# A change to a kernel

A Trainium2 kernel in Tile for eight cores. Each change is traced through the code before it is run; then its result is given, and at the end why.

## The reference

~~~python
import numpy as np
import jax
import jax.numpy as jnp
def _softmax(x, axis=-1):
    return jax.nn.softmax(x, axis=axis)
def _gelu(x):
    return jax.nn.gelu(x, approximate=True)
def _silu(x):
    return jax.nn.silu(x)
def _sigmoid(x):
    return jax.nn.sigmoid(x)
def _layernorm(x, axis=-1, eps=1e-05):
    m = jnp.mean(x, axis=axis, keepdims=True)
    v = jnp.var(x, axis=axis, keepdims=True)
    return (x - m) / jnp.sqrt(v + eps)
def _scatter_add(tgt, idx, src, axis=0):
    return tgt.at[idx].add(src)
def _segment_sum(src, seg, n):
    return jax.ops.segment_sum(src, seg, n)
kernel_name = 'mk_cond_resid_d2_seqx_r8_08b205'
def setup_float32(seed: int=0):
    np.random.seed(seed)
    _w = jnp.asarray
    def _rec_inputs():
        import jax
        import jax.numpy as jnp
        _rk = jax.random.key(0)
        x = -0.0003929 + 0.9999 * jax.random.normal(jax.random.fold_in(_rk, 1), (128, 32, 256), jnp.float32)
        _lenS = 32 - jax.random.randint(jax.random.fold_in(_rk, 7), (128,), 0, max(1, 32 // 4) + 1, jnp.int32)
        _lenS2 = 32 - jax.random.randint(jax.random.fold_in(_rk, 8), (128,), 0, max(1, 32 // 4) + 1, jnp.int32)
        cond_2048 = 0.00782532 + 1.00527 * jax.random.normal(jax.random.fold_in(_rk, 11), (128, 256), jnp.float32)
        return (x, cond_2048)
    x, cond_2048 = _rec_inputs()
    def _L0_cond_setup():
        import jax, jax.numpy as jnp
        import numpy as np
        HEADS = 16
        EPS = 1e-06
        def _rms_norm(x, g):
            xf = x.astype(jnp.float32)
            y = xf * jax.lax.rsqrt(jnp.mean(xf * xf, axis=-1, keepdims=True) + EPS)
            return y.astype(x.dtype) * g
        key = jax.random.key(0)
        ks = jax.random.split(key, 6)
        b, n, dim, emb_dim = (4, 256, 256, 256)
        d_head = dim // HEADS
        return {'x': jax.random.normal(ks[0], (b, n, dim), jnp.float32), 'emb': jax.random.normal(ks[1], (b, 1, emb_dim), jnp.float32), 'W_emb': jax.random.normal(ks[2], (emb_dim, 2 * dim), jnp.float32) * emb_dim ** (-0.5), 'b_emb': jnp.zeros((2 * dim,), jnp.float32), 'g_norm': jnp.ones((dim,), jnp.float32), 'W_qkv': jax.random.normal(ks[3], (dim, 3 * dim), jnp.float32) * dim ** (-0.5), 'g_q': jnp.ones((d_head,), jnp.float32), 'g_k': jnp.ones((d_head,), jnp.float32), 'W_out': jax.random.normal(ks[4], (dim, dim), jnp.float32) * dim ** (-0.5)}
    _L0_cond_all = _L0_cond_setup()
    _L0_cond_in = {k: v for k, v in _L0_cond_all.items() if k in ('W_emb', 'b_emb', 'g_norm', 'W_qkv', 'g_q', 'g_k', 'W_out')}
    del _L0_cond_all
    def _L1_cond_setup():
        import jax, jax.numpy as jnp
        import numpy as np
        B, T, D = (16, 128, 256)
        key = jax.random.key(0)
        k0, k1, k2, k3 = jax.random.split(key, 4)
        scale = 1.0 / np.sqrt(D)
        return {'initial_state': jax.random.normal(k0, (B, D), jnp.float32), 'inputs': jax.random.normal(k1, (B, T, D), jnp.float32), 'W_ih': jax.random.normal(k2, (D, 3 * D), jnp.float32) * scale, 'W_hh': jax.random.normal(k3, (D, 3 * D), jnp.float32) * scale, 'b_ih': jnp.zeros((3 * D,), jnp.float32), 'b_hh': jnp.zeros((3 * D,), jnp.float32)}
    _L1_cond_all = _L1_cond_setup()
    _L1_cond_in = {k: v for k, v in _L1_cond_all.items() if k in ('W_ih', 'W_hh', 'b_ih', 'b_hh')}
    del _L1_cond_all
    return {'x': x, 'cond_2048': cond_2048, 'L0_cond_W_emb': _L0_cond_in['W_emb'], 'L0_cond_b_emb': _L0_cond_in['b_emb'], 'L0_cond_g_norm': _L0_cond_in['g_norm'], 'L0_cond_W_qkv': _L0_cond_in['W_qkv'], 'L0_cond_g_q': _L0_cond_in['g_q'], 'L0_cond_g_k': _L0_cond_in['g_k'], 'L0_cond_W_out': _L0_cond_in['W_out'], 'L1_cond_W_ih': _L1_cond_in['W_ih'], 'L1_cond_W_hh': _L1_cond_in['W_hh'], 'L1_cond_b_ih': _L1_cond_in['b_ih'], 'L1_cond_b_hh': _L1_cond_in['b_hh']}
def reference_float32(x, cond_2048, L0_cond_W_emb, L0_cond_b_emb, L0_cond_g_norm, L0_cond_W_qkv, L0_cond_g_q, L0_cond_g_k, L0_cond_W_out, L1_cond_W_ih, L1_cond_W_hh, L1_cond_b_ih, L1_cond_b_hh):
    import jax
    import jax.numpy as jnp
    def _L0_cond_ref(x, emb, W_emb, b_emb, g_norm, W_qkv, g_q, g_k, W_out):
        import jax, jax.numpy as jnp
        import numpy as np
        HEADS = 16
        EPS = 1e-06
        def _rms_norm(x, g):
            xf = x.astype(jnp.float32)
            y = xf * jax.lax.rsqrt(jnp.mean(xf * xf, axis=-1, keepdims=True) + EPS)
            return y.astype(x.dtype) * g
        b, n, dim = x.shape
        h = HEADS
        d = dim // h
        scale_shift = emb @ W_emb + b_emb
        scale, shift = jnp.split(scale_shift, 2, axis=-1)
        xn = _rms_norm(x, g_norm) * (1.0 + scale) + shift
        qkv = xn @ W_qkv
        qkv = qkv.reshape(b, n, 3, h, d)
        q, k, v = jnp.moveaxis(qkv, 2, 0)
        q = jnp.swapaxes(q, 1, 2)
        k = jnp.swapaxes(k, 1, 2)
        v = jnp.swapaxes(v, 1, 2)
        q = _rms_norm(q, g_q)
        k = _rms_norm(k, g_k)
        logits = jnp.einsum('bhqd,bhkd->bhqk', q, k) * d ** (-0.5)
        attn = jax.nn.softmax(logits, axis=-1)
        o = jnp.einsum('bhqk,bhkd->bhqd', attn, v)
        o = jnp.swapaxes(o, 1, 2).reshape(b, n, dim)
        return o + o @ W_out
    def _L1_cond_ref(initial_state, inputs, W_ih, W_hh, b_ih, b_hh):
        import jax, jax.numpy as jnp
        import numpy as np
        B, T, D = (16, 128, 256)
        def cell(h, x):
            gi = x @ W_ih + b_ih
            gh = h @ W_hh + b_hh
            i_r, i_z, i_n = jnp.split(gi, 3, axis=-1)
            h_r, h_z, h_n = jnp.split(gh, 3, axis=-1)
            r = jax.nn.sigmoid(i_r + h_r)
            z = jax.nn.sigmoid(i_z + h_z)
            n = jnp.tanh(i_n + r * h_n)
            h_new = (1.0 - z) * n + z * h
            return (h_new, h_new)
        xs = jnp.swapaxes(inputs, 0, 1)
        _, hs = jax.lax.scan(cell, initial_state, xs)
        return jnp.swapaxes(hs, 0, 1)
    x = x + _L0_cond_ref(x, cond_2048[:, None, :], L0_cond_W_emb, L0_cond_b_emb, L0_cond_g_norm, L0_cond_W_qkv, L0_cond_g_q, L0_cond_g_k, L0_cond_W_out)
    x = x + _L1_cond_ref(cond_2048, x, L1_cond_W_ih, L1_cond_W_hh, L1_cond_b_ih, L1_cond_b_hh)
    return x
_drawn_inputs = setup_float32
def setup_float32(seed=0):
    import zlib
    import numpy as np
    out = dict(_drawn_inputs(seed))
    spreads = {'L0_cond_b_emb': (0.0, 0.1),
     'L0_cond_g_norm': (1.0, 0.2),
     'L0_cond_g_q': (1.0, 0.2),
     'L0_cond_g_k': (1.0, 0.2),
     'L1_cond_b_ih': (0.0, 0.318),
     'L1_cond_b_hh': (0.0, 0.46)}
    factors = {}
    for name, (base, spread) in spreads.items():
        noise = np.random.default_rng([zlib.crc32(name.encode()), seed]).standard_normal(out[name].shape)
        drawn = base * np.exp(spread * noise) if base else spread * noise
        out[name] = jnp.asarray(drawn.astype(out[name].dtype))
    for name, factor in factors.items():
        out[name] = (out[name] * factor).astype(out[name].dtype)
    return out
def setup_inputs():
    return {k: jnp.asarray(v).astype(jnp.bfloat16) for k, v in setup_float32(0).items()}
def reference(**inputs):
    out = reference_float32(**{k: v.astype(jnp.float32) for k, v in inputs.items()})
    return jax.tree.map(lambda v: v.astype(jnp.bfloat16), out)
~~~

## The kernel

This version passes the check below.

~~~python
import concourse.bass as bass
import concourse.tile as tile
from concourse import mybir
from concourse.masks import make_identity
BF = mybir.dt.bfloat16
F32 = mybir.dt.float32
AF = mybir.ActivationFunctionType
OP = mybir.AluOpType
ET = mybir.EngineType
AX = mybir.AxisListType
def input_shard_spec():
    sh = ("core_a", "core_b", "hbm")
    return {"x": (sh, None, None), "cond_2048": (sh, None)}
def kernel(tc, ins, outs):
    nc = tc.nc
    out = outs[0]
    V_, A_, P_, T_ = nc.vector, nc.scalar, nc.gpsimd, nc.tensor
    def row(ap, n):
        return ap.rearrange("(o n) -> o n", o=1)
    def mm(o, l, r, start, stop=True):
        return T_.matmul(o, lhsT=l, rhs=r, start=start, stop=stop, skip_group_check=True)
    with tc.sbuf_pool(name="sb", bufs=1) as sb, tc.psum_pool(name="ps", bufs=1) as psp, \
            tc.manual_schedule(engines={ET.PE, ET.Activation, ET.DVE, ET.Pool}):
        PS = psp.tile([128, 8, 512], F32, name="PS")
        x_sb = sb.tile([128, 4, 256], BF, name="x_sb")
        cond = sb.tile([16, 256], BF, name="cond")
        wemb = sb.tile([128, 2, 512], BF, name="wemb")
        wqkv = sb.tile([128, 2, 768], BF, name="wqkv")
        wout = sb.tile([128, 2, 256], BF, name="wout")
        wih = sb.tile([128, 2, 768], BF, name="wih")
        whh = sb.tile([128, 2, 768], BF, name="whh")
        bemb = sb.tile([1, 512], BF, name="bemb")
        gn = sb.tile([1, 256], BF, name="gn")
        gqk = sb.tile([1, 2, 16], BF, name="gqk")
        bias2 = sb.tile([2, 768], BF, name="bias2")
        xin = ins["x"][:, :, :].rearrange("(g j) t c -> g t j c", j=4)
        kp = lambda n: ins[n][:, :].rearrange("(k p) n -> p k n", p=128)
        A_.preload_act_table_set("natural_log_exp_and_others")
        for g in range(4):
            nc.sync.dma_start(out=x_sb[32 * g:32 * g + 32], in_=xin[g])
        nc.scalar.dma_start(out=cond[:], in_=ins["cond_2048"][:, :])
        nc.scalar.dma_start(out=wemb[:], in_=kp("L0_cond_W_emb"))
        nc.sync.dma_start(out=wqkv[:], in_=kp("L0_cond_W_qkv"))
        ident = sb.tile([128, 128], BF, name="ident")
        make_identity(nc, ident[:])
        P_.dma_start(out=bemb[:], in_=row(ins["L0_cond_b_emb"][:], 512))
        P_.dma_start(out=gn[:], in_=row(ins["L0_cond_g_norm"][:], 256))
        mask8 = sb.tile([128, 8], BF, name="mask8")
        P_.memset(mask8[:], 1.0)
        P_.affine_select(out=mask8[:], in_=mask8[:], pattern=[[-16, 8]], compare_op=OP.is_ge, fill=0.0, base=0, channel_multiplier=1)
        P_.affine_select(out=mask8[:], in_=mask8[:], pattern=[[16, 8]], compare_op=OP.is_ge, fill=0.0, base=15, channel_multiplier=-1)
        P_.dma_start(out=gqk[:, 0], in_=row(ins["L0_cond_g_q"][:], 16))
        P_.dma_start(out=gqk[:, 1], in_=row(ins["L0_cond_g_k"][:], 16))
        nc.sync.dma_start(out=wout[:], in_=kp("L0_cond_W_out"))
        nc.sync.dma_start(out=wih[:], in_=kp("L1_cond_W_ih"))
        nc.sync.dma_start(out=whh[:], in_=kp("L1_cond_W_hh"))
        P_.dma_start(out=bias2[0:1, :], in_=row(ins["L1_cond_b_ih"][:], 768))
        P_.dma_start(out=bias2[1:2, :], in_=row(ins["L1_cond_b_hh"][:], 768))
        ones = sb.tile([128, 512], BF, name="ones")
        V_.memset(ones[:], 1.0)
        eps = sb.tile([128, 1], F32, name="eps")
        V_.memset(eps[:], 1e-6)
        selc = sb.tile([2, 3], BF, name="selc")
        V_.memset(selc[:], 0.5)
        V_.memset(selc[:, 0:1], 1.0)
        V_.memset(selc[0:1, 1:2], 1.0)
        V_.memset(selc[0:1, 2:3], 0.0)
        bl = sb.tile([128, 4, 32], BF, name="bl")
        V_.memset(bl[:], 0.0)
        trz = sb.tile([128, 32, 2], F32, name="trz")
        P_.memset(trz[:], 0.0)
        def warm(n, cols=128):
            for _ in range(n):
                mm(PS[:, 7, 512 - cols:512], ones[:, 0:128], ones[:, 0:cols], False)
        mm(PS[:, 7, :], ones[:, 0:128], ones[:], True)
        warm(7, 512)
        identh = sb.tile([128, 128], BF, name="identh")
        ident2 = sb.tile([128, 128], BF, name="ident2")
        ident4 = sb.tile([128, 128], BF, name="ident4")
        E32 = sb.tile([32, 4, 128], BF, name="E32")
        mask2 = sb.tile([128, 2, 32], BF, name="mask2")
        mc = sb.tile([128, 2], F32, name="mc")
        idm = sb.tile([128, 2, 128], BF, name="idm")
        wom = sb.tile([128, 2, 2, 256], BF, name="wom")
        wa = sb.tile([128, 2, 768], BF, name="wa")
        G = sb.tile([128, 2, 16], BF, name="G")
        SH = sb.tile([128, 2, 16], BF, name="SH")
        condT = sb.tile([128, 2, 16], BF, name="condT")
        kcol = sb.tile([128, 1], F32, name="kcol")
        cols = sb.tile([128, 4], F32, name="cols")
        gqx = sb.tile([1, 2, 8, 16], BF, name="gqx")
        S = sb.tile([128, 2, 33, 16], BF, name="S")
        Bm = [sb.tile([128, 2, 16], BF, name=f"Bm{i}") for i in range(2)]
        Am = [sb.tile([128, 2, 16], BF, name=f"Am{i}") for i in range(2)]
        tz = [sb.tile([128, 32], F32, name=f"tz{i}") for i in range(2)]
        xm = [sb.tile([128, 2, 256], BF, name=f"xm{i}") for i in range(2)]
        oneh = sb.tile([16, 4, 4, 32], BF, name="oneh")
        SHV = sb.tile([16, 256], BF, name="SHV")
        vt = [sb.tile([128, 2, 256], BF, name=f"vt{i}") for i in range(2)]
        kbd = [sb.tile([128, 16, 2, 32], BF, name=f"kbd{i}") for i in range(2)]
        qn = [sb.tile([128, 2, 256], BF, name=f"qn{i}") for i in range(2)]
        kqs = [sb.tile([128, 4, 256], BF, name=f"kqs{i}") for i in range(2)]
        sq = [sb.tile([128, 4, 256], BF, name=f"sq{i}") for i in range(2)]
        kh = [sb.tile([128, 512], BF, name=f"kh{i}") for i in range(2)]
        lnr = [sb.tile([32, 256], F32, name=f"lnr{i}") for i in range(2)]
        rT = [sb.tile([32, 256], BF, name=f"rT{i}") for i in range(2)]
        ssq = sb.tile([128, 4], F32, name="ssq")
        rr = sb.tile([128, 4], F32, name="rr")
        junk = [sb.tile([128, 256], BF, name=f"junk{i}") for i in range(4)]
        dg = [sb.tile([128, 128], BF, name=f"dg{i}") for i in range(4)]
        pes = [sb.tile([128, 16, 32], BF, name=f"pe{i}") for i in range(4)]
        pts = [sb.tile([128, 16, 32], BF, name=f"pt{i}") for i in range(4)]
        oTs = [sb.tile([128, 2, 2, 4, 32], BF, name=f"oT{i}") for i in range(4)]
        sms = [sb.tile([128, 16], F32, name=f"sm{i}") for i in range(4)]
        rss = [sb.tile([128, 16], F32, name=f"rs{i}") for i in range(4)]
        nms = [sb.tile([128, 4, 4], BF, name=f"nm{i}") for i in range(4)]
        x2T = sb.tile([128, 2, 32, 4, 4], BF, name="x2T")
        bcol = sb.tile([128, 6, 3], F32, name="bcol")
        gir = [sb.tile([128, 8, 2, 16], BF, name=f"gir{i}") for i in range(2)]
        giz = [sb.tile([128, 8, 2, 16], BF, name=f"giz{i}") for i in range(2)]
        gin = [sb.tile([128, 8, 2, 16, 2], BF, name=f"gin{i}") for i in range(2)]
        every = sb.tile([128, 4, 8, 256], BF, name="every")
        stage = sb.tile([128, 4, 256], BF, name="stage")
        for j in range(4):
            if j % 2 == 0:
                A_.activation(junk[j][:], x_sb[:, j], AF.Square, accum_out=ssq[:, j:j + 1])
            else:
                V_.scalar_tensor_tensor(junk[j][:], x_sb[:, j], 1.0, x_sb[:, j], OP.mult, OP.mult, accum_out=ssq[:, j:j + 1])
        A_.activation(rr[:], ssq[:], AF.Ln, scale=1.0 / 256, bias=eps[:])
        A_.activation(rr[:], rr[:], AF.Exp, scale=-0.5)
        pm = PS[:, 3]
        for k in range(2):
            mm(pm[:, k * 16:k * 16 + 16], cond[:, k * 128:k * 128 + 128], ident[0:16, 0:16], k == 0)
        V_.tensor_copy(condT[:], pm[:, 0:32].rearrange("p (k b) -> p k b", k=2))
        for m in range(2):
            mm(pm[:, 128 + m:129 + m], gn[:, m * 128:m * 128 + 128], ones[0:1, 0:1], False)
        for m in range(4):
            o = pm[:, 64 + m * 16:80 + m * 16]
            mm(o, bemb[:, m * 128:m * 128 + 128], ones[0:1, 0:16], False)
            for k in range(2):
                mm(o, wemb[:, k, m * 128:m * 128 + 128], condT[:, k], False)
        V_.tensor_copy(oneh[:], ident[0:16, 0:16].rearrange("b (g j) -> b j g", j=4).unsqueeze(3).to_broadcast([16, 4, 4, 32]))
        for i in range(4):
            V_.tensor_copy(bl[:, i, 8 * i:8 * i + 8], mask8[:])
        for j in range(4):
            V_.tensor_scalar_mul(dg[j][:], ident[:], rr[:, j:j + 1])
            h, j2 = j // 2, j % 2
            for k in range(2):
                mm(PS[:, 4 * h, k * 256 + j2 * 128:k * 256 + j2 * 128 + 128], x_sb[:, j, k * 128:k * 128 + 128], dg[j][:], j2 == 0 and k == 0)
        V_.tensor_copy(SH[:], pm[:, 96:128].rearrange("p (m b) -> p m b", m=2))
        V_.tensor_copy(cols[:, 0:2], pm[:, 128:130])
        V_.scalar_tensor_tensor(G[:], pm[:, 64:96].rearrange("p (m b) -> p m b", m=2), 1.0, cols[:, 0:2].unsqueeze(2).to_broadcast([128, 2, 16]), OP.add, OP.mult)
        def bc(a, h):
            return a.rearrange("p (g j) -> p j g", j=4)[:, 2 * h:2 * h + 2].unsqueeze(3).to_broadcast([128, 2, 4, 32])
        tok = lambda a: a.rearrange("p (j g t) -> p j g t", j=2, g=4)
        def kq_c0(i):
            return (256 if i < 2 else 0) + (i % 2) * 128
        def pkq(h, i):
            return PS[:, 4 * h + 1 + i // 2, (i % 2) * 256:(i % 2) * 256 + 256]
        def shift_mm(h, w):
            for i in (2 * w, 2 * w + 1):
                for k in range(2):
                    mm(tok(pkq(h, i)), wqkv[:, k, kq_c0(i):kq_c0(i) + 128], bc(SH[:, k], h), i % 2 == 0 and k == 0)
        def modulate(h):
            for k in range(2):
                V_.tensor_tensor(tok(xm[h][:, k]), tok(PS[:, 4 * h, k * 256:k * 256 + 256]), bc(G[:, k], h), OP.mult)
        def kq_mm(h, w):
            for i in (2 * w, 2 * w + 1):
                for k in range(2):
                    mm(pkq(h, i), wqkv[:, k, kq_c0(i):kq_c0(i) + 128], xm[h][:, k], False)
        def kq_ev(h, w):
            kq = kqs[h][:, 2 * w:2 * w + 2]
            A_.copy(kq, PS[:, 4 * h + 1 + w].rearrange("p (i n) -> p i n", i=2))
            (V_ if h == 0 else P_).tensor_tensor(sq[h][:, 2 * w:2 * w + 2], kq, kq, OP.mult)
        def ss_mm(h, w):
            for i in (2 * w, 2 * w + 1):
                mm(PS[0:32, 4 * h + 3, 0:256], bl[:, i], sq[h][:, i], i == 0)
        def rsq(h):
            A_.activation(lnr[h][:], PS[0:32, 4 * h + 3, 0:256], AF.Ln, scale=1.0 / 16, bias=eps[0:32])
            A_.activation(rT[h][:], lnr[h][:], AF.Exp, scale=-0.5)
        def rb_mm(h):
            for i in range(4):
                mm(pkq(h, i), E32[:, i], rT[h][:], i % 2 == 0)
        def normed(h):
            V_.scalar_tensor_tensor(kh[h][:], kqs[h][:, 0:2].rearrange("p i n -> p (i n)"), kcol[:], PS[:, 4 * h + 1], OP.mult, OP.mult)
            V_.tensor_tensor(kbd[h][:], kh[h][:].rearrange("p (b k) -> p b k", k=32).unsqueeze(2).to_broadcast([128, 16, 2, 32]), mask2[:].unsqueeze(1).to_broadcast([128, 16, 2, 32]), OP.mult)
            V_.tensor_tensor(qn[h][:].rearrange("p i n -> p (i n)"), kqs[h][:, 2:4].rearrange("p i n -> p (i n)"), PS[:, 4 * h + 2], OP.mult)
        def v_mm(h):
            pv = PS[:, 4 * h]
            for j2 in range(2):
                o = pv[:, j2 * 256:j2 * 256 + 256]
                for k in range(2):
                    mm(o, xm[h][:, k, j2 * 128:j2 * 128 + 128], wqkv[:, k, 512:768], j2 == 0 and k == 0)
                mm(o, oneh[:, 2 * h + j2].rearrange("b g t -> b (g t)"), SHV[:], False)
        def v_ev(h):
            A_.copy(vt[h][:], PS[:, 4 * h].rearrange("p (j c) -> p j c", j=2))
        def regs(j):
            h, j2 = j // 2, j % 2
            b0, cb = 4 * h, 128 * j2
            return h, j2, b0, cb, PS[:, b0:b0 + 4, cb:cb + 128]
        def att_a(j):
            h, j2, b0, cb, Lb = regs(j)
            pe, nm = pes[j], nms[j]
            for half in range(2):
                for g in range(4):
                    for r in range(4):
                        rows = slice(32 * r, 32 * r + 32)
                        mm(PS[32 * g:32 * g + 32, b0 + r, cb + half * 64:cb + half * 64 + 64], qn[h][rows, half, j2 * 128 + g * 32:j2 * 128 + g * 32 + 32],
                           kbd[h][rows, half * 8 + j2 * 4 + g].rearrange("p s k -> p (s k)"), half == 0)
            for u in range(2):
                v = Lb[:, 2 * u:2 * u + 2].rearrange("p r (h k) -> p r h k", k=32)
                V_.tensor_reduce(nm[:, 2 * u:2 * u + 2], v, op=OP.max, axis=AX.X, negate=True)
            for u in range(2):
                for r in (2 * u, 2 * u + 1):
                    mm(Lb[:, r].rearrange("p (h k) -> p h k", k=32), ident[:], nm[:, r].unsqueeze(2).to_broadcast([128, 4, 32]), False)
                hs = slice(8 * u, 8 * u + 8)
                A_.activation(pe[:, hs].rearrange("p (r h) k -> p r (h k)", r=2), Lb[:, 2 * u:2 * u + 2], AF.Exp)
        def att_b(j):
            h, j2, b0, cb, Lb = regs(j)
            pe, pt, sm, rs = pes[j], pts[j], sms[j], rss[j]
            for u in range(2):
                hs = slice(8 * u, 8 * u + 8)
                V_.tensor_reduce(sm[:, hs], pe[:, hs], op=OP.add, axis=AX.X)
                V_.reciprocal(rs[:, hs], sm[:, hs])
                P_.tensor_tensor(pe[:, hs], pe[:, hs], rs[:, hs].unsqueeze(2).to_broadcast([128, 8, 32]), OP.mult)
        def att_c(j):
            h, j2, b0, cb, Lb = regs(j)
            pe, pt, oT = pes[j], pts[j], oTs[j]
            for u in range(2):
                hs = slice(8 * u, 8 * u + 8)
                V_.transpose(pt[:, hs].rearrange("p h k -> p (h k)"), pe[:, hs].rearrange("p h k -> p (h k)"))
            ptv = pt[:].rearrange("p (r f s) x -> p r f (s x)", r=4, f=2)
            for half in range(2):
                for r in range(4):
                    h0 = half * 128 + r * 32
                    for g in range(4):
                        rows = slice(32 * g, 32 * g + 32)
                        mm(PS[32 * r:32 * r + 32, b0 + g, cb + half * 64:cb + half * 64 + 64], vt[h][rows, j2, h0:h0 + 32], ptv[rows, r, half], half == 0)
            oTv = oT[:].rearrange("p f s g x -> p g (f s) x")
            for u in range(2):
                A_.copy(oTv[:, 2 * u:2 * u + 2], PS[:, b0 + 2 * u:b0 + 2 * u + 2, cb:cb + 128].rearrange("p g (h x) -> p g h x", x=32))
            X = PS[:, b0 + 3 - j2, 256:512].rearrange("p (m n) -> p m n", m=2)
            for m in range(2):
                mm(X[:, m], x_sb[:, j, m * 128:m * 128 + 128], ident[:], m == 0)
            for m in range(2):
                for s in range(2):
                    mm(X[:, m], idm[:, s], oT[:, m, s].rearrange("p g x -> p (g x)"), False)
                for half in range(2):
                    for s in range(2):
                        mm(X[:, m], wom[:, s, half, m * 128:m * 128 + 128], oT[:, half, s].rearrange("p g x -> p (g x)"), False)
            A_.copy(x2T[:, :, :, :, j].rearrange("p m t g -> p m g t"), X.rearrange("p m (g t) -> p m g t", g=4))
        shift_mm(0, 0)
        modulate(0)
        kq_mm(0, 0)
        shift_mm(0, 1)
        kq_mm(0, 1)
        modulate(1)
        V_.tensor_copy(gqx[:], gqk[:].unsqueeze(2).to_broadcast([1, 2, 8, 16]))
        kq_ev(0, 0)
        shift_mm(1, 0)
        kq_mm(1, 0)
        ss_mm(0, 0)
        kq_ev(0, 1)
        shift_mm(1, 1)
        kq_mm(1, 1)
        ss_mm(0, 1)
        kq_ev(1, 0)
        rsq(0)
        for s in range(2):
            mm(PS[:, 3, 256 + s:257 + s], gqx[:, s].rearrange("o h d -> o (h d)"), ones[0:1, 0:1], s == 0)
        V_.tensor_copy(cols[:, 2:4], PS[:, 3, 256:258])
        V_.scalar_tensor_tensor(kcol[:], cols[:, 2:3], 0.25, cols[:, 3:4], OP.mult, OP.mult)
        for k in range(2):
            mm(PS[0:16, 7, 256:512], SH[:, k], wqkv[:, k, 512:768], k == 0)
        V_.tensor_copy(SHV[:], PS[0:16, 7, 256:512])
        V_.tensor_copy(E32[:].rearrange("p i (h d) -> p (i h) d", d=16), ident[0:32, 0:32].unsqueeze(2).to_broadcast([32, 32, 16]))
        V_.tensor_reduce(mc[:], mask8[:].rearrange("p (a s) -> p s a", s=2), op=OP.add, axis=AX.X)
        V_.tensor_copy(mask2[:], mc[:].unsqueeze(2).to_broadcast([128, 2, 32]))
        rb_mm(0)
        kq_ev(1, 1)
        v_mm(0)
        ss_mm(1, 0)
        ss_mm(1, 1)
        normed(0)
        v_ev(0)
        rsq(1)
        rb_mm(1)
        att_a(0)
        normed(1)
        att_a(1)
        v_mm(1)
        v_ev(1)
        for s in range(2):
            V_.tensor_scalar_mul(idm[:, s], ident[:], mc[:, s:s + 1])
            V_.tensor_scalar_mul(wom[:, s], wout[:], mc[:, s:s + 1])
        att_b(0)
        att_a(2)
        att_c(0)
        att_b(1)
        att_a(3)
        att_c(1)
        att_b(2)
        att_b(3)
        att_c(2)
        att_c(3)
        A_.preload_act_table_set("exp_and_others")
        V_.tensor_scalar_mul(wa[:], whh[:], 0.5)
        V_.tensor_scalar_mul(S[:, :, 0], condT[:], -2.0)
        V_.tensor_scalar_mul(Bm[0][:], condT[:], 2.0)
        V_.tensor_scalar_mul(identh[:], ident[:], -0.5)
        V_.tensor_scalar_mul(ident2[:], ident[:], 2.0)
        V_.tensor_scalar_mul(ident4[:], ident[:], 4.0)
        R = PS[:, 0, 0:32]
        Z = PS[:, 1, 0:32]
        N = PS[:, 2, 0:64]
        so = PS[:, 2, 64:128]
        nn = PS[:, 2, 128:160]
        for m in range(6):
            mm(PS[:, 4, 3 * m:3 * m + 3], bias2[:, m * 128:m * 128 + 128], selc[:], m == 0)
        V_.tensor_copy(bcol[:], PS[:, 4, 0:18].rearrange("p (m s) -> p m s", s=3))
        for i in range(2):
            for c in range(2):
                V_.tensor_copy(gin[i][:, :, c, :, 0], bcol[:, 4 + c, 2:3].unsqueeze(2).to_broadcast([128, 8, 16]))
        gsl = lambda gate: PS[:, (3, 5, 6)[gate], 0:256].rearrange("p (c t b) -> p c t b", c=2, t=8)
        def gi_mm(g, gate):
            for c in range(2):
                m = slice(gate * 256 + c * 128, gate * 256 + c * 128 + 128)
                for k in range(2):
                    mm(gsl(gate)[:, c], wih[:, k, m], x2T[:, k, g * 8:(g + 1) * 8].rearrange("p t g j -> p t (g j)"), c == 0 and k == 0)
        def gi_ev(g, gate):
            o = (gir, giz, gin)[gate][g % 2]
            o = (o[:, :, :, :, 1] if gate == 2 else o[:]).rearrange("p t c b -> p c t b")
            s = 1 if gate == 2 else 0
            if gate == 0:
                for c in range(2):
                    A_.activation(o[:, c], gsl(gate)[:, c], AF.Identity, bias=bcol[:, gate * 2 + c, s:s + 1])
            else:
                V_.tensor_tensor(o, gsl(gate), bcol[:, gate * 2:gate * 2 + 2, s:s + 1].unsqueeze(3).to_broadcast([128, 2, 8, 16]), OP.add)
        def inject(t, gate):
            p, tl = (t // 8) % 2, t % 8
            mm((R, Z, N)[gate], (ident2, ident2, ident4)[gate][:], (gir, giz, gin)[gate][p][:, tl], True)
        def hmm(t, gate, W, v):
            for c in range(2):
                m = slice(gate * 256 + c * 128, gate * 256 + c * 128 + 128)
                for k in range(2):
                    if gate < 2:
                        mm((R, Z)[gate][:, c * 16:c * 16 + 16], W[:, k, m], v[:, k, :], False)
                    else:
                        mm(N[:, c * 32:c * 32 + 32].rearrange("p (b s) -> p b s", s=2), W[:, k, m],
                           v[:, k, :].unsqueeze(2).to_broadcast([128, 16, 2]), False)
        v3 = lambda a: a.rearrange("p (c b) -> p c b", c=2)
        with tc.collective(replica_groups=[list(range(8))], shared_outs=[every[:]], sems=4) as cc:
            def out_pe(c):
                for m in range(2):
                    o = PS[:, 4, m * 128:m * 128 + 128]
                    mm(o, x2T[:, m, c * 8:c * 8 + 8].rearrange("p t g j -> p (t g j)"), ident[:], m == 0)
                    mm(o, S[:, m, c * 8 + 1:c * 8 + 9, :].rearrange("p t b -> p (t b)"), identh[:], False)
            def out_ev(c):
                A_.copy(stage[:, c], PS[:, 4, 0:256])
            def out_send(c):
                cc.remote_dma_broadcast_einops(every[:, c], stage[:, c], remote_sem=cc.sems[c], repeat="R p f -> S p R f")
                cc.wait_inc(cc.sems[c], 16, acquire=[every[:, c]])
                for t in range(8):
                    nc.sync.dma_start(out=out[:, c * 8 + t, :].rearrange("(r b) e -> b r e", r=8), in_=every[t * 16:t * 16 + 16, c])
            for gate in range(3):
                gi_mm(0, gate)
            for gate in range(3):
                gi_ev(0, gate)
            fill = {}
            def put(t, *fs):
                fill.setdefault(t, []).extend(fs)
            for c in range(1, 4):
                b = 8 * (c - 1)
                for gate in range(3):
                    put(b + 1 + gate, lambda c=c, gate=gate: gi_mm(c, gate), lambda c=c, gate=gate: gi_ev(c, gate))
            for c in range(3):
                b = 8 * c + 8
                put(b, lambda c=c: out_pe(c), lambda c=c: out_ev(c))
                put(b + 1, lambda c=c: out_send(c))
            for t in range(32):
                put(t, lambda: warm(4))
            for t in range(32):
                q = t % 2
                inject(t, 0)
                if t > 0:
                    hmm(t, 0, wa, Am[q])
                inject(t, 1)
                if t > 0:
                    hmm(t, 1, wa, Am[q])
                hmm(t, 0, whh, Bm[q])
                inject(t, 2)
                if t > 0:
                    hmm(t, 2, wa, Am[q])
                hmm(t, 2, whh, Bm[q])
                hmm(t, 1, whh, Bm[q])
                A_.activation(trz[:, :, 1], R, AF.Tanh, scale=0.25)
                A_.activation(tz[q][:], Z, AF.Tanh, scale=-0.25)
                V_.tensor_tensor_scan(so, trz[:].rearrange("p a s -> p (a s)"), N, 0.0, OP.mult, OP.add)
                An = Am[1 - q][:]
                Bn = Bm[1 - q][:]
                V_.scalar_tensor_tensor(An, v3(tz[q][:]), 1.0, S[:, :, t], OP.subtract, OP.mult)
                A_.activation(nn, so.rearrange("p (a s) -> p a s", s=2)[:, :, 1], AF.Tanh, scale=0.25)
                V_.scalar_tensor_tensor(Bn, v3(tz[q][:]), 1.0, v3(nn), OP.add, OP.mult)
                for f in fill.get(t, []):
                    f()
                V_.scalar_tensor_tensor(S[:, :, t + 1], An, -0.5, Bn, OP.mult, OP.subtract)
            out_pe(3)
            out_ev(3)
            out_send(3)
~~~

## The check

Each version is built for the chip and then run in the instruction-level simulator with its race detector on. The run must end, and the outputs must be finite and agree with the reference within bounds. A version can fail by a data race, a semaphore race, a deadlock, NaN or inf, wrong values, a read of memory that it has not written, or a refusal by the build. The simulator fills memory that was never written with NaN and refuses most reads of bytes that still belong to an earlier tile. Tile gives a tile its slot at its first write; tiles of one tag take their slots in the order in which the code first writes them, while other ready work may be reordered; a deadlock over slots is found when the kernel is built. The race detector takes semaphore waits and drains, with what follows from them, as order. Queue order serves between TensorE's matmuls and transposes, except in the row-tile case below; on another engine it does not order a compute instruction's write after an earlier compute instruction's read, whatever the distance. It also counts as data races, when nothing orders them, two engines on one PSUM bank and 32-partition quadrant, reads included; two matmuls from different row tiles of one tiling mode into one bank and quadrant; and two Pool instructions in which different Q7 cores both read or both write the same 16 partitions, the cores being counted from each operand's start partition. A wait on an engine's compute instruction covers its earlier compute instructions. Most reads of SBUF or PSUM bytes last written under another tensor's name are refused, padding included.

## Change 1, to the kernel above

~~~diff
--- before.py
+++ after.py
@@ -35,12 +35,12 @@
         bias2 = sb.tile([2, 768], BF, name="bias2")
         xin = ins["x"][:, :, :].rearrange("(g j) t c -> g t j c", j=4)
         kp = lambda n: ins[n][:, :].rearrange("(k p) n -> p k n", p=128)
-        A_.preload_act_table_set("natural_log_exp_and_others")
         for g in range(4):
-            nc.sync.dma_start(out=x_sb[32 * g:32 * g + 32], in_=xin[g])
-        nc.scalar.dma_start(out=cond[:], in_=ins["cond_2048"][:, :])
+            (nc.sync, nc.scalar)[g % 2].dma_start(out=x_sb[32 * g:32 * g + 32], in_=xin[g])
+        nc.sync.dma_start(out=cond[:], in_=ins["cond_2048"][:, :])
         nc.scalar.dma_start(out=wemb[:], in_=kp("L0_cond_W_emb"))
         nc.sync.dma_start(out=wqkv[:], in_=kp("L0_cond_W_qkv"))
+        A_.preload_act_table_set("natural_log_exp_and_others")
         ident = sb.tile([128, 128], BF, name="ident")
         make_identity(nc, ident[:])
         P_.dma_start(out=bemb[:], in_=row(ins["L0_cond_b_emb"][:], 512))
@@ -51,11 +51,11 @@
         P_.affine_select(out=mask8[:], in_=mask8[:], pattern=[[16, 8]], compare_op=OP.is_ge, fill=0.0, base=15, channel_multiplier=-1)
         P_.dma_start(out=gqk[:, 0], in_=row(ins["L0_cond_g_q"][:], 16))
         P_.dma_start(out=gqk[:, 1], in_=row(ins["L0_cond_g_k"][:], 16))
+        P_.dma_start(out=bias2[0:1, :], in_=row(ins["L1_cond_b_ih"][:], 768))
+        P_.dma_start(out=bias2[1:2, :], in_=row(ins["L1_cond_b_hh"][:], 768))
         nc.sync.dma_start(out=wout[:], in_=kp("L0_cond_W_out"))
         nc.sync.dma_start(out=wih[:], in_=kp("L1_cond_W_ih"))
         nc.sync.dma_start(out=whh[:], in_=kp("L1_cond_W_hh"))
-        P_.dma_start(out=bias2[0:1, :], in_=row(ins["L1_cond_b_ih"][:], 768))
-        P_.dma_start(out=bias2[1:2, :], in_=row(ins["L1_cond_b_hh"][:], 768))
         ones = sb.tile([128, 512], BF, name="ones")
         V_.memset(ones[:], 1.0)
         eps = sb.tile([128, 1], F32, name="eps")
@@ -80,8 +80,6 @@
         E32 = sb.tile([32, 4, 128], BF, name="E32")
         mask2 = sb.tile([128, 2, 32], BF, name="mask2")
         mc = sb.tile([128, 2], F32, name="mc")
-        idm = sb.tile([128, 2, 128], BF, name="idm")
-        wom = sb.tile([128, 2, 2, 256], BF, name="wom")
         wa = sb.tile([128, 2, 768], BF, name="wa")
         G = sb.tile([128, 2, 16], BF, name="G")
         SH = sb.tile([128, 2, 16], BF, name="SH")
@@ -96,7 +94,7 @@
         xm = [sb.tile([128, 2, 256], BF, name=f"xm{i}") for i in range(2)]
         oneh = sb.tile([16, 4, 4, 32], BF, name="oneh")
         SHV = sb.tile([16, 256], BF, name="SHV")
-        vt = [sb.tile([128, 2, 256], BF, name=f"vt{i}") for i in range(2)]
+        vt = [sb.tile([128, 2, 2, 8, 2, 16], BF, name=f"vt{i}") for i in range(2)]
         kbd = [sb.tile([128, 16, 2, 32], BF, name=f"kbd{i}") for i in range(2)]
         qn = [sb.tile([128, 2, 256], BF, name=f"qn{i}") for i in range(2)]
         kqs = [sb.tile([128, 4, 256], BF, name=f"kqs{i}") for i in range(2)]
@@ -110,7 +108,7 @@
         dg = [sb.tile([128, 128], BF, name=f"dg{i}") for i in range(4)]
         pes = [sb.tile([128, 16, 32], BF, name=f"pe{i}") for i in range(4)]
         pts = [sb.tile([128, 16, 32], BF, name=f"pt{i}") for i in range(4)]
-        oTs = [sb.tile([128, 2, 2, 4, 32], BF, name=f"oT{i}") for i in range(4)]
+        oTs = [sb.tile([128, 2, 4, 32], BF, name=f"oT{i}") for i in range(4)]
         sms = [sb.tile([128, 16], F32, name=f"sm{i}") for i in range(4)]
         rss = [sb.tile([128, 16], F32, name=f"rs{i}") for i in range(4)]
         nms = [sb.tile([128, 4, 4], BF, name=f"nm{i}") for i in range(4)]
@@ -121,6 +119,17 @@
         gin = [sb.tile([128, 8, 2, 16, 2], BF, name=f"gin{i}") for i in range(2)]
         every = sb.tile([128, 4, 8, 256], BF, name="every")
         stage = sb.tile([128, 4, 256], BF, name="stage")
+        for i in range(2):
+            P_.memset(vt[i][:], 0.0)
+        V_.tensor_copy(E32[:].rearrange("p i (h d) -> p (i h) d", d=16), ident[0:32, 0:32].unsqueeze(2).to_broadcast([32, 32, 16]))
+        V_.tensor_copy(oneh[:], ident[0:16, 0:16].rearrange("b (g j) -> b j g", j=4).unsqueeze(3).to_broadcast([16, 4, 4, 32]))
+        V_.tensor_scalar_mul(identh[:], ident[:], -0.5)
+        V_.tensor_scalar_mul(ident2[:], ident[:], 2.0)
+        V_.tensor_scalar_mul(ident4[:], ident[:], 4.0)
+        for i in range(4):
+            V_.tensor_copy(bl[:, i, 8 * i:8 * i + 8], mask8[:])
+        V_.tensor_reduce(mc[:], mask8[:].rearrange("p (a s) -> p s a", s=2), op=OP.add, axis=AX.X)
+        V_.tensor_copy(mask2[:], mc[:].unsqueeze(2).to_broadcast([128, 2, 32]))
         for j in range(4):
             if j % 2 == 0:
                 A_.activation(junk[j][:], x_sb[:, j], AF.Square, accum_out=ssq[:, j:j + 1])
@@ -139,9 +148,7 @@
             mm(o, bemb[:, m * 128:m * 128 + 128], ones[0:1, 0:16], False)
             for k in range(2):
                 mm(o, wemb[:, k, m * 128:m * 128 + 128], condT[:, k], False)
-        V_.tensor_copy(oneh[:], ident[0:16, 0:16].rearrange("b (g j) -> b j g", j=4).unsqueeze(3).to_broadcast([16, 4, 4, 32]))
-        for i in range(4):
-            V_.tensor_copy(bl[:, i, 8 * i:8 * i + 8], mask8[:])
+        warm(8)
         for j in range(4):
             V_.tensor_scalar_mul(dg[j][:], ident[:], rr[:, j:j + 1])
             h, j2 = j // 2, j % 2
@@ -171,7 +178,7 @@
         def kq_ev(h, w):
             kq = kqs[h][:, 2 * w:2 * w + 2]
             A_.copy(kq, PS[:, 4 * h + 1 + w].rearrange("p (i n) -> p i n", i=2))
-            (V_ if h == 0 else P_).tensor_tensor(sq[h][:, 2 * w:2 * w + 2], kq, kq, OP.mult)
+            V_.tensor_tensor(sq[h][:, 2 * w:2 * w + 2], kq, kq, OP.mult)
         def ss_mm(h, w):
             for i in (2 * w, 2 * w + 1):
                 mm(PS[0:32, 4 * h + 3, 0:256], bl[:, i], sq[h][:, i], i == 0)
@@ -193,20 +200,23 @@
                     mm(o, xm[h][:, k, j2 * 128:j2 * 128 + 128], wqkv[:, k, 512:768], j2 == 0 and k == 0)
                 mm(o, oneh[:, 2 * h + j2].rearrange("b g t -> b (g t)"), SHV[:], False)
         def v_ev(h):
-            A_.copy(vt[h][:], PS[:, 4 * h].rearrange("p (j c) -> p j c", j=2))
+            for s in range(2):
+                A_.copy(vt[h][:, s, :, :, s].rearrange("p j a d -> p (j a) d"), PS[:, 4 * h].rearrange("p (a s d) -> p a s d", s=2, d=16)[:, :, s])
         def regs(j):
             h, j2 = j // 2, j % 2
             b0, cb = 4 * h, 128 * j2
             return h, j2, b0, cb, PS[:, b0:b0 + 4, cb:cb + 128]
-        def att_a(j):
+        def att_l(j):
             h, j2, b0, cb, Lb = regs(j)
-            pe, nm = pes[j], nms[j]
             for half in range(2):
                 for g in range(4):
                     for r in range(4):
                         rows = slice(32 * r, 32 * r + 32)
                         mm(PS[32 * g:32 * g + 32, b0 + r, cb + half * 64:cb + half * 64 + 64], qn[h][rows, half, j2 * 128 + g * 32:j2 * 128 + g * 32 + 32],
                            kbd[h][rows, half * 8 + j2 * 4 + g].rearrange("p s k -> p (s k)"), half == 0)
+        def att_a(j):
+            h, j2, b0, cb, Lb = regs(j)
+            pe, nm = pes[j], nms[j]
             for u in range(2):
                 v = Lb[:, 2 * u:2 * u + 2].rearrange("p r (h k) -> p r h k", k=32)
                 V_.tensor_reduce(nm[:, 2 * u:2 * u + 2], v, op=OP.max, axis=AX.X, negate=True)
@@ -229,70 +239,72 @@
             for u in range(2):
                 hs = slice(8 * u, 8 * u + 8)
                 V_.transpose(pt[:, hs].rearrange("p h k -> p (h k)"), pe[:, hs].rearrange("p h k -> p (h k)"))
-            ptv = pt[:].rearrange("p (r f s) x -> p r f (s x)", r=4, f=2)
+            ptv = pt[:].rearrange("p (r f s) x -> p r f s x", r=4, f=2)
             for half in range(2):
-                for r in range(4):
-                    h0 = half * 128 + r * 32
-                    for g in range(4):
-                        rows = slice(32 * g, 32 * g + 32)
-                        mm(PS[32 * r:32 * r + 32, b0 + g, cb + half * 64:cb + half * 64 + 64], vt[h][rows, j2, h0:h0 + 32], ptv[rows, r, half], half == 0)
-            oTv = oT[:].rearrange("p f s g x -> p g (f s) x")
-            for u in range(2):
-                A_.copy(oTv[:, 2 * u:2 * u + 2], PS[:, b0 + 2 * u:b0 + 2 * u + 2, cb:cb + 128].rearrange("p g (h x) -> p g h x", x=32))
+                for s in range(2):
+                    for r in range(4):
+                        for g in range(4):
+                            rows = slice(32 * g, 32 * g + 32)
+                            mm(PS[32 * r:32 * r + 32, b0 + g, cb + half * 32:cb + half * 32 + 32], vt[h][rows, s, j2, half * 4 + r].rearrange("p s d -> p (s d)"),
+                               ptv[rows, r, half, s], half == 0 and s == 0)
+            A_.copy(oT[:].rearrange("p f g x -> p g f x"), PS[:, b0:b0 + 4, cb:cb + 64].rearrange("p g (f x) -> p g f x", x=32))
             X = PS[:, b0 + 3 - j2, 256:512].rearrange("p (m n) -> p m n", m=2)
             for m in range(2):
                 mm(X[:, m], x_sb[:, j, m * 128:m * 128 + 128], ident[:], m == 0)
             for m in range(2):
-                for s in range(2):
-                    mm(X[:, m], idm[:, s], oT[:, m, s].rearrange("p g x -> p (g x)"), False)
+                mm(X[:, m], ident[:], oT[:, m].rearrange("p g x -> p (g x)"), False)
                 for half in range(2):
-                    for s in range(2):
-                        mm(X[:, m], wom[:, s, half, m * 128:m * 128 + 128], oT[:, half, s].rearrange("p g x -> p (g x)"), False)
+                    mm(X[:, m], wout[:, half, m * 128:m * 128 + 128], oT[:, half].rearrange("p g x -> p (g x)"), False)
             A_.copy(x2T[:, :, :, :, j].rearrange("p m t g -> p m g t"), X.rearrange("p m (g t) -> p m g t", g=4))
         shift_mm(0, 0)
+        shift_mm(0, 1)
         modulate(0)
         kq_mm(0, 0)
-        shift_mm(0, 1)
         kq_mm(0, 1)
         modulate(1)
-        V_.tensor_copy(gqx[:], gqk[:].unsqueeze(2).to_broadcast([1, 2, 8, 16]))
         kq_ev(0, 0)
         shift_mm(1, 0)
-        kq_mm(1, 0)
         ss_mm(0, 0)
         kq_ev(0, 1)
+        kq_mm(1, 0)
+        ss_mm(0, 1)
+        rsq(0)
         shift_mm(1, 1)
         kq_mm(1, 1)
-        ss_mm(0, 1)
+        for k in range(2):
+            mm(PS[0:16, 7, 256:512], SH[:, k], wqkv[:, k, 512:768], k == 0)
+        V_.tensor_copy(gqx[:], gqk[:].unsqueeze(2).to_broadcast([1, 2, 8, 16]))
+        V_.tensor_copy(SHV[:], PS[0:16, 7, 256:512])
         kq_ev(1, 0)
-        rsq(0)
         for s in range(2):
             mm(PS[:, 3, 256 + s:257 + s], gqx[:, s].rearrange("o h d -> o (h d)"), ones[0:1, 0:1], s == 0)
+        for m in range(6):
+            mm(PS[:, 3, 258 + 3 * m:261 + 3 * m], bias2[:, m * 128:m * 128 + 128], selc[:], False)
         V_.tensor_copy(cols[:, 2:4], PS[:, 3, 256:258])
         V_.scalar_tensor_tensor(kcol[:], cols[:, 2:3], 0.25, cols[:, 3:4], OP.mult, OP.mult)
-        for k in range(2):
-            mm(PS[0:16, 7, 256:512], SH[:, k], wqkv[:, k, 512:768], k == 0)
-        V_.tensor_copy(SHV[:], PS[0:16, 7, 256:512])
-        V_.tensor_copy(E32[:].rearrange("p i (h d) -> p (i h) d", d=16), ident[0:32, 0:32].unsqueeze(2).to_broadcast([32, 32, 16]))
-        V_.tensor_reduce(mc[:], mask8[:].rearrange("p (a s) -> p s a", s=2), op=OP.add, axis=AX.X)
-        V_.tensor_copy(mask2[:], mc[:].unsqueeze(2).to_broadcast([128, 2, 32]))
+        V_.tensor_copy(bcol[:], PS[:, 3, 258:276].rearrange("p (m s) -> p m s", s=3))
+        for i in range(2):
+            for c in range(2):
+                P_.tensor_copy(gin[i][:, :, c, :, 0], bcol[:, 4 + c, 2:3].unsqueeze(2).to_broadcast([128, 8, 16]))
         rb_mm(0)
+        v_mm(0)
         kq_ev(1, 1)
-        v_mm(0)
+        normed(0)
         ss_mm(1, 0)
         ss_mm(1, 1)
-        normed(0)
         v_ev(0)
         rsq(1)
+        A_.preload_act_table_set("exp_and_others")
+        att_l(0)
+        att_l(1)
         rb_mm(1)
+        v_mm(1)
         att_a(0)
         normed(1)
+        v_ev(1)
         att_a(1)
-        v_mm(1)
-        v_ev(1)
-        for s in range(2):
-            V_.tensor_scalar_mul(idm[:, s], ident[:], mc[:, s:s + 1])
-            V_.tensor_scalar_mul(wom[:, s], wout[:], mc[:, s:s + 1])
+        att_l(2)
+        att_l(3)
         att_b(0)
         att_a(2)
         att_c(0)
@@ -303,24 +315,14 @@
         att_b(3)
         att_c(2)
         att_c(3)
-        A_.preload_act_table_set("exp_and_others")
         V_.tensor_scalar_mul(wa[:], whh[:], 0.5)
         V_.tensor_scalar_mul(S[:, :, 0], condT[:], -2.0)
         V_.tensor_scalar_mul(Bm[0][:], condT[:], 2.0)
-        V_.tensor_scalar_mul(identh[:], ident[:], -0.5)
-        V_.tensor_scalar_mul(ident2[:], ident[:], 2.0)
-        V_.tensor_scalar_mul(ident4[:], ident[:], 4.0)
         R = PS[:, 0, 0:32]
         Z = PS[:, 1, 0:32]
         N = PS[:, 2, 0:64]
         so = PS[:, 2, 64:128]
         nn = PS[:, 2, 128:160]
-        for m in range(6):
-            mm(PS[:, 4, 3 * m:3 * m + 3], bias2[:, m * 128:m * 128 + 128], selc[:], m == 0)
-        V_.tensor_copy(bcol[:], PS[:, 4, 0:18].rearrange("p (m s) -> p m s", s=3))
-        for i in range(2):
-            for c in range(2):
-                V_.tensor_copy(gin[i][:, :, c, :, 0], bcol[:, 4 + c, 2:3].unsqueeze(2).to_broadcast([128, 8, 16]))
         gsl = lambda gate: PS[:, (3, 5, 6)[gate], 0:256].rearrange("p (c t b) -> p c t b", c=2, t=8)
         def gi_mm(g, gate):
             for c in range(2):
@@ -378,7 +380,7 @@
                 put(b, lambda c=c: out_pe(c), lambda c=c: out_ev(c))
                 put(b + 1, lambda c=c: out_send(c))
             for t in range(32):
-                put(t, lambda: warm(4))
+                put(t, lambda: warm(6))
             for t in range(32):
                 q = t % 2
                 inject(t, 0)
~~~

### Trace

1. The hunks, in order.
 - Input DMAs: `x_sb` loads alternate sync and scalar, `cond` moves to sync, the activation preload moves below them.
 - `bias2` DMAs move up on Pool.
 - `idm` and `wom` are dropped. `vt` becomes `[128, 2, 2, 8, 2, 16]`, `oTs` becomes `[128, 2, 4, 32]`.
 - Added early: Pool memsets of `vt`; E32, oneh, identh, ident2, ident4, bl, mc and mask2 built earlier on Vector.
 - `warm(8)` on bank 7.
 - `kq_ev`: the square is always on Vector.
 - `v_ev`: two strided copies into `vt`.
 - `att_a` is split into `att_l` (logit matmuls) and `att_a` (max, subtract, exp).
 - `att_c`: zero-padded V, 32-column outputs, one copy to `oT`, `ident`/`wout` in place of `idm`/`wom`.
 - Order: shift_mm(0,1) and SHV earlier, bias matmuls into bank 3 columns 258:276, `gin` seeds on Pool, exp preload after `rsq(1)`, `att_l(0); att_l(1)` together, `att_l(2); att_l(3)` together.
 - `warm(6)` in the recurrence.

2. DMAs and preload. Each of the four `x_sb[32 * g:32 * g + 32]` slices is still written once, and `cond`, `wemb` and `wqkv` once each. `bias2` rows 0 and 1 are both loaded before the bias matmuls consume them. The first preload still precedes the first `AF.Square`.

3. Early constants. `ident` and `mask8` are Pool products made above the new Vector lines. `bl` was zeroed by `V_.memset(bl[:], 0.0)` before its blocks are filled. `mask2` reads `mc`, written one line above. Both tiles are whole before `ss_mm(0,0)` and `normed(0)`. Tracked dependencies supply the semaphores, since manual schedule only fixes the order.

4. Is the new `vt` fully written, in the right place? The memset covers all 1024 columns. `vt[h][:, s, :, :, s]` has j stride 256, a stride 32 and eight a per j, so `(j a)` merges into 16 steps of 32. The source splits 512 columns into (a=16, s=2, d=16), so head 2a+s lands in its own half with zeros in the other. Counts are 128×16×16 on both sides. Nothing unwritten is read.

5. `att_c` by hand, j=0. The stationary operand `vt[h][rows, s, j2, half * 4 + r]` is 32×32, for heads 8·half+2r+s. `ptv[rows, r, half, s]` has 32 query columns. Row tile g writes bank b0+g, partitions 32r, columns 0:32 for half 0 and 32:64 for half 1. Start is set only at half 0, s=0. The s=1 matmul finds set bits and adds; half 1, s=0 finds the bits that start cleared and overwrites; half 1, s=1 adds. Row tile g never shares a bank with another row tile. The zero halves make the sum place 16 dims of each head in the proper partitions, so `ident` and `wout` without masks are right. `oT` as (f, g, x) agrees with `"p g x -> p (g x)"`.

6. Bias in bank 3. The gqx matmul at s==0 starts the bank after `rsq(0)` has read columns 0:256. Columns 256:276 then have clear bits until first written, so the six `False` matmuls overwrite. `P_.tensor_copy(gin...)` reads SBUF `bcol`, which Pool may do. Each bias output is 128×3 and `bcol` takes 18 columns: 258+18=276, as written.

7. Bank 7. `warm(8)` adds finite sums in columns 384:512. The SHV matmul then starts columns 256:512 for partitions 0 to 15 and is read before `ss_mm(1, 0)` starts there. In the recurrence nothing reads bank 7, so `warm(6)` is harmless.

8. Activation sets. After `rsq(1)`, the last Ln, the remaining functions are Copy, Exp, Tanh and Identity, so the moved preload loses no Ln.

9. Does splitting logits from max subtraction keep the accumulation bits? `att_l(0)` uses banks 0 to 3: columns 0:64 with `half == 0` as start, columns 64:128 without. After it, bits are set in columns 0:128 of each bank and quadrant. `att_l(1)` has the same h=0, so the same banks 0 to 3, with cb=128. Its half 0 matmul to columns 128:192 carries start. The Trainium skill's PSUM page states that such a matmul clears the bits over the whole 2 KiB bank on the quadrants it writes, leaving the data. Over g=0..3 and r=0..3 this covers all four quadrants of all four banks. Columns 0:128 now hold logits with clear bits; only columns 128:256 end with set bits.

10. Next user of columns 0:128: `att_a(0)`. The Vector `tensor_reduce` still sees correct logits, giving `nm` = −max. Then `mm(Lb[:, r]..., ident[:], nm[:, r]..., False)` runs without start onto clear bits. By the same rule it overwrites, so the region holds −max alone for all 32 keys. Can anything between set those bits? `rb_mm(1)` writes banks 5 and 6, `v_mm(1)` writes bank 4; neither touches banks 0 to 3. Before the change `att_a(0)` finished its subtraction before `att_a(1)` issued its start, so the add held.

11. Consequence for j=0. `pe` = exp(−max), equal for every key of a head, so after `att_b` each weight is 1/32. The normalized q and k keep max small, so exp and the reciprocal stay finite. Attention becomes a plain mean of v. For j=1, bits of columns 128:256 remain set, so subtraction adds properly. The pair `att_l(2); att_l(3)` repeats the clearing in banks 4 to 7, so j=2 is uniform as well and j=3 is right. Half of the 16 sequences per core carry wrong attention into `x2T`, and from there into the residual and the GRU input.

12. Races at the new order: `att_l(1)` and `att_a(0)` use one bank from TensorE, Vector and Scalar, all inside tile `PS`, where tracking serializes same-bank pairs of engines. In `att_l` row tile r always targets bank b0+r. No conflict emerges.

13. Weighing. The cleared bits are certain on every schedule, because TensorE keeps issue order, and they raise no error. Logits of order one replaced by a constant alter the attention average well beyond bf16 rounding. The forecast is a run that ends with finite but wrong outputs.

Verdict before the run: it gives wrong values (chance of passing: 4 in 100).

### Result

The version gave wrong values.

~~~text
AssertionError: relative error 1.453402e-01 > 2e-2
assert 0.14534017024954513 < 0.02
~~~

## Trying a fix

Steps 9 to 11 found the fault: the starts in `att_l(1)` and `att_l(3)` leave j=0 and j=2 with uniform attention, hence relative error 1.453402e-01 against the 2e-2 bound. Each pair's second logit group must open without a start.

~~~diff
--- before.py
+++ after.py
@@ -214,5 +214,5 @@
                         rows = slice(32 * r, 32 * r + 32)
                         mm(PS[32 * g:32 * g + 32, b0 + r, cb + half * 64:cb + half * 64 + 64], qn[h][rows, half, j2 * 128 + g * 32:j2 * 128 + g * 32 + 32],
-                           kbd[h][rows, half * 8 + j2 * 4 + g].rearrange("p s k -> p (s k)"), half == 0)
+                           kbd[h][rows, half * 8 + j2 * 4 + g].rearrange("p s k -> p (s k)"), half == 0 and j2 == 0)
         def att_a(j):
             h, j2, b0, cb, Lb = regs(j)
~~~

The j2=0 starts clear every bank and quadrant of the pair. Columns 128:256 stay clear until j2=1 overwrites them, and columns 0:128 keep set bits for `att_a`. Between the paired calls nothing else writes those banks. The starts in `att_c` follow both subtractions of their pair. No address, order or tile size changes, so no race is added. What remains is a second numerical fault hidden by the first, which recounting V packing and bias columns does not show. Chance of passing: 94 in 100.

The patched version passed the check.

The pass confirms that the second group's start was the fault and that no second numerical fault hid behind it; the patched version was not run on a chip. The patch cures the fault: it changes one flag, adds no order and keeps the back-to-back `att_l` calls, so nothing of the change is given up. The one line serves both pairs, banks 0 to 3 and 4 to 7, and the printed code shows no other place to mend.

## Why change 1 failed

The rule that decides the case is on the PSUM page of the Trainium skill: a start clears the written-bits, not the data, over the whole 2 KiB bank on the quadrants written, and a matmul without start overwrites where the bit is clear. Before the change `att_a(0)` issued its subtraction before `att_a(1)` issued its start, and likewise for j=2 and 3. A chip would be harmed too: the page describes trn2 as giving wrong numbers and no error.

The trace in hindsight. The forecast was right, and for the right cause. Step 9 decided it, by following the second start over the whole bank; steps 10 and 11 hold as well, with 4 sequences for each of j=0 and j=2, 8 of 16 per core. Step 3's "`ident` and `mask8` are Pool products" rests for `ident` on the unprinted body of `make_identity`. The patched version changes only the start flag, so its pass also bears out, under the check, what steps 2 to 8 and 12 concluded on the padded `vt`, the bank 3 biases, bank 7, the moved preload and races.

To carry over. When matmul groups sharing a PSUM bank and quadrant are issued together ahead of a later accumulating matmul, check that no later group's start clears the written-bits of a region still to be added to, even where the columns are disjoint.
